# A change to a kernel

A Trainium2 kernel in Tile for eight cores. Each change is traced through the code before it is run; then its result is given, and at the end why.

## The inputs

From the reference program:

~~~python
kernel_name = 'mk_decoder_postln_d1_seqx_r8_4e7def'
~~~

The reference program's inputs, by name, type and shape, before any split over the cores:

~~~text
x: bfloat16 [128, 64, 128]
ctx_1024: bfloat16 [128, 64, 128]
L0_attn_Wq: bfloat16 [128, 128]
L0_attn_bq: bfloat16 [128]
L0_attn_Wk: bfloat16 [128, 128]
L0_attn_bk: bfloat16 [128]
L0_attn_Wv: bfloat16 [128, 128]
L0_attn_bv: bfloat16 [128]
L0_attn_Wg: bfloat16 [128, 128]
L0_attn_bg: bfloat16 [128]
L0_attn_Wo: bfloat16 [128, 128]
L0_attn_bo: bfloat16 [128]
L0_attn_gamma: bfloat16 [128]
L0_attn_beta: bfloat16 [128]
L0_xattn_wq_w: bfloat16 [128, 128]
L0_xattn_wq_b: bfloat16 [128]
L0_xattn_wk_w: bfloat16 [128, 128]
L0_xattn_wk_b: bfloat16 [128]
L0_xattn_wv_w: bfloat16 [128, 128]
L0_xattn_wv_b: bfloat16 [128]
L0_xattn_wo_w: bfloat16 [128, 128]
L0_xattn_wo_b: bfloat16 [128]
L0_ffn_w_qkv: bfloat16 [128, 384]
L0_ffn_w_o: bfloat16 [128, 128]
L0_ffn_g1: bfloat16 [128]
L0_ffn_b1: bfloat16 [128]
L0_ffn_wg: bfloat16 [128, 8]
L0_ffn_w1: bfloat16 [8, 128, 512]
L0_ffn_bb1: bfloat16 [8, 512]
L0_ffn_w2: bfloat16 [8, 512, 128]
L0_ffn_bb2: bfloat16 [8, 128]
L0_ffn_g2: bfloat16 [128]
L0_ffn_b2: bfloat16 [128]
~~~

## The kernel

This version passes the check below.

~~~python
import math
import ml_dtypes
import numpy as np
from concourse import mybir
BF = mybir.dt.bfloat16
F32 = mybir.dt.float32
ACTF = mybir.ActivationFunctionType
ALU = mybir.AluOpType
AX = mybir.AxisListType
NT = 1024
RS8 = 1.0 / math.sqrt(8.0)
NS = 4
W = NT // NS
NB = 16 // NS
NTI = 8 // NS
NG = 4 // NS
OFFS = [0, 5, 10, 15]
LNEXP = "natural_log_exp_and_others"
GELU = "gelu_apprx_tanh_and_others"
def input_shard_spec():
    ax = ("core_a", "core_b", "hbm")
    return {"x": (ax, None, None), "ctx_1024": (ax, None, None)}
def tables():
    p = np.arange(128)
    q = np.arange(64)
    ident = np.eye(128)
    cen = np.eye(128) - 1.0 / 128
    ones = np.full((128, 128), 1.0 / 128)
    one1 = np.ones((128, 64))
    cmask = (q[None, :] >= (p % 64)[:, None]).astype(np.float64)
    cb = np.concatenate([ident, cen, ones, one1, cmask], axis=1).astype(ml_dtypes.bfloat16)
    maskj = ((p[:, None] % 32) // 8 == np.arange(4)[None, :]).astype(np.float64)
    d = q[None, :] - (p % 64)[:, None]
    ret = np.where(d >= 0, np.power(0.99, np.maximum(d, 0)) * RS8, 0.0)
    eps = np.full((128, 1), 1e-5)
    cf = np.concatenate([maskj, ret, eps], axis=1).astype(np.float32)
    return cb, cf
def kernel(tc, ins, outs):
    nc = tc.nc
    cb_np, cf_np = tables()
    cb_d = nc.inline_tensor(cb_np, name="cb_tab")
    cf_d = nc.inline_tensor(cf_np, name="cf_tab")
    V, S, T, G, SP = nc.vector, nc.scalar, nc.tensor, nc.gpsimd, nc.sync
    with (
        tc.sbuf_pool(name="const", bufs=1) as cp,
        tc.sbuf_pool(name="act", bufs=1) as ap_,
        tc.sbuf_pool(name="work", bufs=2) as wp,
    ):
        def after(inst, earlier):
            for e in earlier:
                tc.add_manual_dep(inst, e.name, mybir.DependencyInfo(mybir.DependencyClass.NoSync, mybir.DependencyReason.DATA), reason="order")
        acts = []
        def table(name):
            i = S.preload_act_table_set(name)
            after(getattr(i, "ins", i), acts)
            acts.clear()
            return getattr(i, "ins", i)
        def actq(**kw):
            i = S.activation(**kw)
            acts.append(getattr(i, "ins", i))
            return acts[-1]
        S.preload_act_table_set("sigmoid_and_others")
        xin = ap_.tile([128, 8, 128], BF, name="xin")
        cin = ap_.tile([128, 8, 128], BF, name="cin")
        cb = cp.tile([128, cb_np.shape[1]], BF, name="cb")
        cf = cp.tile([128, cf_np.shape[1]], F32, name="cf")
        xv = ins["x"].rearrange("b s d -> (b s) d").rearrange("(t p) d -> p t d", p=128)
        cv = ins["ctx_1024"].rearrange("b s d -> (b s) d").rearrange("(t p) d -> p t d", p=128)
        def wload(eng, key, shape=None, src=None, name=None):
            a = ins[key]
            t = cp.tile(shape or list(a.shape), BF, name=name or key)
            eng.dma_start(out=t[:], in_=src if src is not None else a[:, :])
            return t
        vec1 = ["L0_attn_bv", "L0_attn_bg", "L0_attn_bk", "L0_attn_bq", "L0_attn_gamma", "L0_attn_beta", "L0_attn_bo"]
        vec2 = ["L0_xattn_wq_b", "L0_xattn_wk_b", "L0_xattn_wv_b", "L0_xattn_wo_b", "L0_ffn_g1", "L0_ffn_b1"]
        rows1 = cp.tile([32, 128], BF, name="rows1")
        rows2 = cp.tile([32, 128], BF, name="rows2")
        SP.dma_start(out=xin[:, 0:4, :], in_=xv[:, 0:4, :])
        S.dma_start(out=cb[:], in_=cb_d[:, :])
        SP.dma_start(out=xin[:, 4:8, :], in_=xv[:, 4:8, :])
        wk = wload(S, "L0_attn_Wk")
        wq = wload(SP, "L0_attn_Wq")
        S.dma_start(out=cf[:], in_=cf_d[:, :])
        wv = wload(SP, "L0_attn_Wv")
        wg = wload(S, "L0_attn_Wg")
        for i, v in enumerate(vec1):
            G.dma_start(out=rows1[i:i + 1, :], in_=ins[v].rearrange("(o d) -> o d", o=1))
        x_wk = wload(SP, "L0_xattn_wk_w")
        x_wv = wload(SP, "L0_xattn_wv_w")
        SP.dma_start(out=cin[:], in_=cv)
        wo = wload(SP, "L0_attn_Wo")
        x_wq = wload(SP, "L0_xattn_wq_w")
        x_wo = wload(SP, "L0_xattn_wo_w")
        for i, v in enumerate(vec2):
            G.dma_start(out=rows2[i:i + 1, :], in_=ins[v].rearrange("(o d) -> o d", o=1))
        f_qkv = wload(SP, "L0_ffn_w_qkv")
        f_wo = wload(SP, "L0_ffn_w_o")
        f_wg = wload(SP, "L0_ffn_wg")
        f_bb2 = wload(SP, "L0_ffn_bb2")
        f_bb1 = wload(SP, "L0_ffn_bb1")
        w1 = wload(SP, "L0_ffn_w1", [128, 8, 512], ins["L0_ffn_w1"].rearrange("e d f -> d e f"))
        w2 = wload(SP, "L0_ffn_w2", [128, 8, 4, 128], ins["L0_ffn_w2"].rearrange("e (p c) d -> p e c d", c=4))
        g2b = cp.tile([128, 128], BF, name="g2b")
        b2b = cp.tile([128, 128], BF, name="b2b")
        for t, k in ((g2b, "L0_ffn_g2"), (b2b, "L0_ffn_b2")):
            SP.dma_start(out=t[:], in_=ins[k][:].partition_broadcast(128))
        ID = cb[:, 0:128]
        CEN = cb[:, 128:256]
        ONE = cb[:, 256:384]
        ONE1 = cb[0:1, 384:448]
        MSK = cb[:, 448:512]
        MJ = [cf[:, j:j + 1] for j in range(4)]
        RET = cf[:, 4:68]
        EPS = cf[:, 68:69]
        vx1 = ap_.tile([128, 16, 8, 32], BF, name="vx1")
        vx2 = ap_.tile([128, 16, 8, 18], BF, name="vx2")
        vx3 = ap_.tile([128, 16, 8, 18], BF, name="vx3")
        V.memset(vx1[:], 0.0)
        for v in (vx2, vx3):
            V.memset(v[:], 0.0)
            for h2 in range(2):
                G.memset(v[64 * h2:64 * h2 + 64, :, :, 9 * h2 + 8:9 * h2 + 9], 1.0)
        mhalf = cp.tile([128, 8], F32, name="mhalf")
        V.memset(mhalf[:], -0.5)
        psum = tc.psum_pool(name="psA", bufs=3)
        pp = psum.__enter__()
        def mi(n=512, dt=F32):
            return pp.tile([128, n], dt, name="mi", tag="mi", bufs=3)
        def zct():
            return pp.tile([128, W], F32, name="zc", tag="zc", bufs=2)
        def sc():
            return pp.tile([128, 512], F32, name="sc", tag="sc", bufs=3)
        def big(name):
            return ap_.tile([128, NT], BF, name=name)
        xT, cT, qT, kT, k2T, oT, x1T, x2T, gT, nT, hT = [
            big(n) for n in ("xT", "cT", "qT", "kT", "k2T", "oT", "x1T", "x2T", "gT", "nT", "hT")]
        qm = ap_.tile([128, 4, NT], BF, name="qm")
        pT = ap_.tile([128, 8, NT], BF, name="pT")
        osb = ap_.tile([128, 8, 128], BF, name="osb")
        rall = ap_.tile([128, 8, 32], F32, name="rall")
        cols1 = cp.tile([128, 32], F32, name="cols1")
        cols2 = cp.tile([128, 32], F32, name="cols2")
        colsb = cp.tile([128, 2, 32], BF, name="colsb")
        bb1c = cp.tile([128, 4, 8], F32, name="bb1c")
        cbias = cp.tile([128, 2], F32, name="cbias")
        woc = cp.tile([128, 128], BF, name="woc")
        fwoc = cp.tile([128, 128], BF, name="fwoc")
        xw = {n: cp.tile([128, 128], BF, name="xw" + n) for n in "qkvo"}
        def col(v):
            if v in vec1:
                i = vec1.index(v)
                return cols1[:, i:i + 1]
            i = vec2.index(v)
            return cols2[:, i:i + 1]
        def colb(v):
            if v in vec1:
                i = vec1.index(v)
                return colsb[:, 0, i:i + 1]
            i = vec2.index(v)
            return colsb[:, 1, i:i + 1]
        def hs(st):
            return slice(st * W, st * W + W)
        def h5(hf):
            return slice(hf * 512, hf * 512 + 512)
        def transpose_in(src, dst, st, ev):
            pt = mi(1024, BF)
            for t in range(NTI):
                T.transpose(pt[:, t * 128:(t + 1) * 128], src[:, st * NTI + t, :], ID)
            ev(dst[:, hs(st)], pt[:, 0:W])
        def vcopy(o, i):
            V.tensor_copy(out=o, in_=i)
        def scopy(o, i):
            S.activation(out=o, in_=i, func=ACTF.Copy)
        def proj(lhsT, rhsT, st):
            pt = mi()
            T.matmul(pt[:, 0:W], lhsT=lhsT, rhs=rhsT[:, hs(st)], start=True, stop=True)
            return pt[:, 0:W]
        def vadd(dst, pt, st, bias):
            if bias is None:
                V.tensor_copy(out=dst[:, hs(st)], in_=pt)
            else:
                V.tensor_scalar(out=dst[:, hs(st)], in0=pt, scalar1=bias, scalar2=None, op0=ALU.add)
        def qmask(st):
            for j in range(4):
                V.tensor_scalar(out=qm[:, j, hs(st)], in0=qT[:, hs(st)], scalar1=MJ[j], scalar2=None, op0=ALU.mult)
        def vproj(srcT, wvt, st, brow=None):
            pt = mi()
            pv = pt[:, 0:W].rearrange("p (b x) -> p b x", b=NB)
            wr = wvt.rearrange("p (a h e) -> p a h e", h=2, e=8)
            if brow is not None:
                br = brow.rearrange("p (a h e) -> p a h e", h=2, e=8)
                for h2 in range(2):
                    T.matmul(pv[64 * h2:64 * h2 + 64].rearrange("p b (a e) -> p b a e", e=8), lhsT=ONE1,
                             rhs=br[:, :, h2, :].unsqueeze(1).to_broadcast([1, NB, 8, 8]),
                             start=True, stop=False, tile_position=(0, 64 * h2))
            for h2 in range(2):
                for bi in range(NB):
                    b = st * NB + bi
                    T.matmul(pv[64 * h2:64 * h2 + 64, bi, :], lhsT=srcT[:, b * 64:b * 64 + 64],
                             rhs=wr[:, :, h2, :], start=brow is None, stop=brow is None or bi == NB - 1, tile_position=(0, 64 * h2))
            return pt[:, 0:W]
        def vevac(pt, vx, st, w, engs):
            pv = pt.rearrange("p (b a e) -> p b a e", b=NB, a=8)
            for h2 in range(2):
                r = slice(64 * h2, 64 * h2 + 64)
                engs[h2](vx[r, st * NB:st * NB + NB, :, h2 * w:h2 * w + 8], pv[r])
        def scores(kT_, g4, g):
            pt = sc()
            r = slice(32 * g, 32 * g + 32)
            pv = pt[:].rearrange("p (jj b q) -> p jj b q", jj=2, b=4)
            for bi in range(4):
                b = g4 * 4 + bi
                cs = slice(b * 64, b * 64 + 64)
                for h2 in range(2):
                    T.matmul(pv[64 * h2:64 * h2 + 64, :, bi, :], lhsT=kT_[r, cs], rhs=qm[r, h2::2, cs],
                             start=True, stop=True, tile_position=(32 * g, 64 * h2))
            return pt
        def pdst(g4, g):
            return pT[:, 2 * g:2 * g + 2, g4 * 256:(g4 + 1) * 256]
        def ln_tail(zc, bias, dst, st):
            sq = wp.tile([128, W], BF, name=f"sq{st}")
            if bias is None:
                S.activation(out=sq[:], in_=zc[:], func=ACTF.Square)
            else:
                S.activation(out=sq[:], in_=zc[:], func=ACTF.Square, bias=bias)
            yield
            pv = mi()
            T.matmul(pv[:, 0:W], lhsT=ONE, rhs=sq[:], start=True, stop=True)
            lnv = wp.tile([128, W], F32, name=f"lnv{st}")
            S.activation(out=lnv[:], in_=pv[:, 0:W], func=ACTF.Ln, bias=EPS)
            yield
            rs = wp.tile([128, W], F32, name=f"rs{st}")
            S.activation(out=rs[:], in_=lnv[:], func=ACTF.Exp, scale=-0.5)
            yield
            if bias is None:
                V.tensor_tensor(out=dst[:, hs(st)], in0=zc[:], in1=rs[:], op=ALU.mult)
            else:
                V.scalar_tensor_tensor(out=dst[:, hs(st)], in0=zc[:], scalar=bias, in1=rs[:], op0=ALU.add, op1=ALU.mult)
            yield
        def prep1():
            pr = mi(1024, BF)
            T.transpose(pr[:, 0:len(vec1)], rows1[0:len(vec1), :], ID[0:len(vec1), 0:len(vec1)])
            V.tensor_copy(out=cols1[:, 0:len(vec1)], in_=pr[:, 0:len(vec1)])
            V.tensor_copy(out=colsb[:, 0, 0:len(vec1)], in_=pr[:, 0:len(vec1)])
        def prep_k():
            for nm, src in (("k", x_wk), ("v", x_wv)):
                pt = mi()
                T.matmul(pt[:, 0:128], lhsT=src[:], rhs=ID, start=True, stop=True)
                S.activation(out=xw[nm][:], in_=pt[:, 0:128], func=ACTF.Copy)
            pr = mi(1024, BF)
            T.transpose(pr[:, 0:len(vec2)], rows2[0:len(vec2), :], ID[0:len(vec2), 0:len(vec2)])
            V.tensor_copy(out=cols2[:, 0:len(vec2)], in_=pr[:, 0:len(vec2)])
            V.tensor_copy(out=colsb[:, 1, 0:len(vec2)], in_=pr[:, 0:len(vec2)])
        def center(src, dst):
            sm = cp.tile([128, 1], F32, name="sm", tag="sm", bufs=2)
            V.tensor_reduce(out=sm[:], in_=src[:], axis=AX.X, op=ALU.add)
            V.tensor_scalar(out=sm[:], in0=sm[:], scalar1=1.0 / 128, scalar2=None, op0=ALU.mult)
            V.tensor_scalar(out=dst[:], in0=src[:], scalar1=sm[:], scalar2=None, op0=ALU.subtract)
        def prep_o():
            center(wo, woc)
            pt = mi()
            T.matmul(pt[:, 0:1], lhsT=CEN, rhs=colb("L0_attn_bo"), start=True, stop=True)
            V.tensor_copy(out=cbias[:, 0:1], in_=pt[:, 0:1])
        def prep_q():
            pt = mi()
            T.matmul(pt[:, 0:128], lhsT=x_wq[:], rhs=ID, start=True, stop=True)
            S.activation(out=xw["q"][:], in_=pt[:, 0:128], func=ACTF.Copy)
            pt = mi()
            T.matmul(pt[:, 0:128], lhsT=x_wo[:], rhs=CEN, start=True, stop=True)
            S.activation(out=xw["o"][:], in_=pt[:, 0:128], func=ACTF.Copy)
            pt = mi()
            T.matmul(pt[:, 0:1], lhsT=CEN, rhs=colb("L0_xattn_wo_b"), start=True, stop=False)
            T.matmul(pt[:, 0:1], lhsT=xw["o"][:], rhs=colb("L0_xattn_wv_b"), start=False, stop=True)
            V.tensor_copy(out=cbias[:, 1:2], in_=pt[:, 0:1])
        def prep_f():
            center(f_wo, fwoc)
            pr = mi(1024, BF)
            for c in range(4):
                T.transpose(pr[:, c * 8:c * 8 + 8], f_bb1[0:8, c::4], ID[0:8, 0:8])
            V.tensor_copy(out=bb1c[:], in_=pr[:, 0:32].rearrange("p (c e) -> p c e", c=4))
        def stage_gate(st):
            pt = proj(wg[:], xT, st)
            actq(out=gT[:, hs(st)], in_=pt, func=ACTF.Sigmoid, bias=col("L0_attn_bg"))
        def ctx_kv(st):
            transpose_in(cin, cT, st, vcopy)
            pt = proj(xw["k"][:], cT, st)
            vadd(k2T, pt, st, col("L0_xattn_wk_b"))
            yield
            vevac(vproj(cT, xw["v"][:], st), vx2, st, 9, (scopy, vcopy))
            yield
        def softmax_pv(vx, st, rbase):
            for tp in range(NTI // 2):
                po = mi()
                pov = po[:, 0:288].rearrange("p (t a w) -> p t a w", t=2, a=8)
                for ti in range(2):
                    t = st * NTI + tp * 2 + ti
                    for bb in range(2):
                        b = 2 * t + bb
                        for pr_ in range(8):
                            T.matmul(pov[64 * bb:64 * bb + 64, ti, pr_, :], lhsT=pT[:, pr_, b * 64:b * 64 + 64],
                                     rhs=vx[:, b, pr_, :], start=True, stop=True, tile_position=(0, 64 * bb))
                pw = po[:, 0:288].rearrange("p (x w) -> p x w", w=9)
                t0 = st * NTI + tp * 2
                r = rall[:, rbase + t0 // 2, :]
                V.reciprocal(out=r, in_=pw[:, :, 8])
                V.tensor_tensor(out=osb[:, t0:t0 + 2, :].rearrange("p t (h e) -> p (t h) e", e=8),
                                in0=pw[:, :, 0:8], in1=r.unsqueeze(2).to_broadcast([128, 32, 8]), op=ALU.mult)
                yield
            pt = mi(1024, BF)
            for ti in range(NTI):
                T.transpose(pt[:, ti * 128:(ti + 1) * 128], osb[:, st * NTI + ti, :], ID)
            V.tensor_copy(out=oT[:, hs(st)], in_=pt[:, 0:W])
            yield
        def attn_softmax(kT_, vx, st, rbase, causal):
            for g4 in range(st * NG, st * NG + NG):
                for g in range(4):
                    pt = scores(kT_, g4, g)
                    S.activation(out=pdst(g4, g), in_=pt[:].rearrange("p (x n) -> p x n", x=2), func=ACTF.Exp, scale=RS8)
                    if causal:
                        o = pdst(g4, g).rearrange("p x (b q) -> p x b q", q=64)
                        V.tensor_tensor(out=o, in0=o, in1=MSK.unsqueeze(1).unsqueeze(1).to_broadcast([128, 2, 4, 64]), op=ALU.mult)
                    yield
            yield from softmax_pv(vx, st, rbase)
        def stream(st):
            vadd(kT, proj(wk[:], xT, st), st, col("L0_attn_bk"))
            vadd(qT, proj(wq[:], xT, st), st, col("L0_attn_bq"))
            yield
            qmask(st)
            vevac(vproj(xT, wv[:], st, rows1[0:1, :]), vx1, st, 8, (scopy, scopy))
            yield
            for g4 in range(st * NG, st * NG + NG):
                for g in range(4):
                    pt = scores(kT, g4, g)
                    o = pdst(g4, g).rearrange("p x (b q) -> p x b q", q=64)
                    mk = RET.unsqueeze(1).unsqueeze(1).to_broadcast([128, 2, 4, 64])
                    if g == 1:
                        tmp = wp.tile([128, 512], BF, name=f"sraw{st}")
                        S.activation(out=tmp[:], in_=pt[:], func=ACTF.Copy)
                        G.tensor_tensor(out=o, in0=tmp[:].rearrange("p (x b q) -> p x b q", x=2, b=4), in1=mk, op=ALU.mult)
                    else:
                        V.tensor_tensor(out=o, in0=pt[:].rearrange("p (x b q) -> p x b q", x=2, b=4), in1=mk, op=ALU.mult)
                    yield
            po = mi()
            vf = vx1[:].rearrange("p b (a r) w -> p b a (r w)", r=2)
            for bi in range(NB):
                b = st * NB + bi
                for par in range(2):
                    for a in range(4):
                        T.matmul(po[32 * a:32 * a + 32, bi * 64:bi * 64 + 64], lhsT=vf[:, b, a, 16 * par:16 * par + 32],
                                 rhs=pT[:, 2 * a + par, b * 64:b * 64 + 64], start=(par == 0), stop=(par == 1),
                                 tile_position=(0, 32 * a))
            S.activation(out=oT[:, hs(st)], in_=po[:, 0:W], func=ACTF.Copy)
            yield
            zc = zct()
            T.matmul(zc[:], lhsT=CEN, rhs=oT[:, hs(st)], start=True, stop=True)
            yield from ln_tail(zc, None, nT, st)
            V.tensor_scalar(out=nT[:, hs(st)], in0=nT[:, hs(st)], scalar1=col("L0_attn_gamma"), scalar2=col("L0_attn_beta"),
                            op0=ALU.mult, op1=ALU.add)
            V.tensor_tensor(out=nT[:, hs(st)], in0=nT[:, hs(st)], in1=gT[:, hs(st)], op=ALU.mult)
            zc = zct()
            T.matmul(zc[:], lhsT=CEN, rhs=xT[:, hs(st)], start=True, stop=False)
            T.matmul(zc[:], lhsT=woc[:], rhs=nT[:, hs(st)], start=False, stop=True)
            yield
            yield from ln_tail(zc, cbias[:, 0:1], x1T, st)
            vadd(qT, proj(xw["q"][:], x1T, st), st, col("L0_xattn_wq_b"))
            qmask(st)
            yield
            yield from attn_softmax(k2T, vx2, st, 0, False)
            zc = zct()
            T.matmul(zc[:], lhsT=CEN, rhs=x1T[:, hs(st)], start=True, stop=False)
            T.matmul(zc[:], lhsT=xw["o"][:], rhs=oT[:, hs(st)], start=False, stop=True)
            yield
            yield from ln_tail(zc, cbias[:, 1:2], x2T, st)
            vadd(kT, proj(f_qkv[:, 128:256], x2T, st), st, None)
            vadd(qT, proj(f_qkv[:, 0:128], x2T, st), st, None)
            yield
            qmask(st)
            vevac(vproj(x2T, f_qkv[:, 256:384], st), vx3, st, 9, (scopy, vcopy))
            yield
            yield from attn_softmax(kT, vx3, st, 4, True)
            zc = zct()
            T.matmul(zc[:], lhsT=CEN, rhs=x2T[:, hs(st)], start=True, stop=False)
            T.matmul(zc[:], lhsT=fwoc[:], rhs=oT[:, hs(st)], start=False, stop=True)
            yield
            yield from ln_tail(zc, None, nT, st)
            V.tensor_scalar(out=hT[:, hs(st)], in0=nT[:, hs(st)], scalar1=col("L0_ffn_g1"), scalar2=col("L0_ffn_b1"),
                            op0=ALU.mult, op1=ALU.add)
            yield
        wr_ = ap_.tile([128, 8, 8], F32, name="wr")
        wT = ap_.tile([8, 8, 128], BF, name="wT")
        def tcols(st, t):
            return slice(st * 512 + t, st * 512 + 512, 4)
        def router(st):
            pl = mi()
            plv = pl[:, 0:32].rearrange("p (t e) -> p t e", e=8)
            for t in range(4):
                T.matmul(plv[:, t, :], lhsT=hT[:, tcols(st, t)], rhs=f_wg[:], start=True, stop=True)
            lg = wp.tile([128, 4, 8], F32, name="lg")
            ex = wp.tile([128, 4, 8], F32, name="ex")
            mk = wp.tile([128, 4, 8], F32, name="mk")
            s8 = wp.tile([128, 4, 8], F32, name="s8")
            wrb = wp.tile([128, 4, 8], BF, name="wrb")
            sm = wp.tile([128, 4], F32, name="smr")
            bc = [128, 4, 8]
            V.tensor_copy(out=lg[:], in_=plv)
            for t in range(4):
                V.max(out=s8[:, t, :], in_=lg[:, t, :])
            V.tensor_tensor(out=mk[:], in0=lg[:], in1=s8[:, :, 1:2].to_broadcast(bc), op=ALU.is_ge)
            V.tensor_tensor(out=lg[:], in0=lg[:], in1=s8[:, :, 0:1].to_broadcast(bc), op=ALU.subtract)
            actq(out=ex[:], in_=lg[:], func=ACTF.Exp)
            yield
            V.tensor_tensor(out=ex[:], in0=ex[:], in1=mk[:], op=ALU.mult)
            V.tensor_reduce(out=sm[:], in_=ex[:], axis=AX.X, op=ALU.add)
            V.reciprocal(out=sm[:], in_=sm[:])
            w = wr_[:, st * 4:st * 4 + 4, :]
            V.tensor_tensor(out=w, in0=ex[:], in1=sm[:].unsqueeze(2).to_broadcast(bc), op=ALU.mult)
            V.tensor_copy(out=wrb[:], in_=w)
            pw8 = mi(1024, BF)
            for t in range(4):
                T.transpose(pw8[0:8, t * 128:(t + 1) * 128], wrb[:, t, :], ID)
            V.tensor_copy(out=wT[:, st * 4:st * 4 + 4, :], in_=pw8[0:8, 0:512].rearrange("p (t n) -> p t n", t=4))
            yield
        prep1()
        for st in range(NS):
            transpose_in(xin, xT, st, vcopy if st % 2 == 0 else scopy)
        for st in range(NS):
            stage_gate(st)
        table(LNEXP)
        def side():
            for _ in range(2 if NS == 4 else 6):
                yield
            prep_k()
            yield
            prep_o()
            yield
            yield from ctx_kv(0)
            prep_q()
            yield
            for st in range(1, NS):
                yield from ctx_kv(st)
            prep_f()
            yield
        done = set()
        def run(st):
            yield from stream(st)
            done.add(st)
            hf = st // (NS // 2)
            if all(i in done for i in range(hf * (NS // 2), (hf + 1) * (NS // 2))):
                yield from router(hf)
        gens = [(run(st), OFFS[st]) for st in range(NS)] + [(side(), 0)]
        step = 0
        live = list(gens)
        while live:
            for item in list(live):
                if step >= item[1] and next(item[0], "end") == "end":
                    live.remove(item)
            step += 1
        psum.__exit__(None, None, None)
        acc = ap_.tile([128, 8, 128], F32, name="acc")
        xb = ap_.tile([128, 8, 128], BF, name="xb")
        fin = ap_.tile([128, 8, 128], BF, name="fin")
        u = ap_.tile([128, 8, 128], F32, name="u")
        every = [ap_.tile([128, 8, 512], BF, name=f"every{i}") for i in range(2)]
        ov = outs[0].rearrange("b s d -> (b s) d").rearrange("(r h p t) d -> h p r (t d)", r=8, h=2, p=128)
        with (
            tc.psum_pool(name="psM", bufs=2, reuse_waits="tile") as pm,
            tc.psum_pool(name="psY", bufs=3, reuse_waits="tile") as py_,
            tc.psum_pool(name="psX", bufs=1, reuse_waits="tile") as px,
        ):
            tg = table(GELU)
            def base(st):
                pb = px.tile([128, 512], F32, name="pb", tag="px")
                for ti in range(4):
                    o = pb[:, ti * 128:(ti + 1) * 128]
                    T.matmul(o, lhsT=hT[:, tcols(st, ti)], rhs=ID, start=True, stop=False)
                    T.matmul(o, lhsT=wT[:, st * 4 + ti, :], rhs=f_bb2[:], start=False, stop=True)
                V.tensor_copy(out=acc[:, st * 4:st * 4 + 4, :], in_=pb[:].rearrange("p (t d) -> p t d", t=4))
            def xbase(st):
                pt = px.tile([128, 1024], BF, name="ptx", tag="px")
                for t in range(4):
                    T.transpose(pt[:, t * 128:(t + 1) * 128], x2T[:, tcols(st, t)], ID)
                V.tensor_tensor(out=xb[:, st * 4:st * 4 + 4, :], in0=pt[:, 0:512].rearrange("p (t d) -> p t d", t=4),
                                in1=b2b[:].unsqueeze(1).to_broadcast([128, 4, 128]), op=ALU.add)
            def mm1(e, c, st, h1):
                pt = pm.tile([128, 1024], F32, name="pm", tag="pm")
                halves = (0, 1) if st is None else (st,)
                for hf in halves:
                    T.matmul(pt[:, h5(hf)], lhsT=w1[:, e, c::4], rhs=hT[:, h5(hf)], start=True, stop=True)
                sl = slice(0, 1024) if st is None else h5(st)
                actq(out=h1[:, c, sl], in_=pt[:, sl], func=ACTF.Gelu_apprx_tanh, bias=bb1c[:, c, e:e + 1])
                if e == 0:
                    after(acts[-1], [tg])
            def mm2(e, t8, h1, pyt, k):
                st, t = t8 // 4, t8 % 4
                o = pyt[:, k * 128:(k + 1) * 128]
                for c in range(4):
                    T.matmul(o, lhsT=h1[:, c, tcols(st, t)], rhs=w2[:, e, c, :], start=(c == 0), stop=(c == 3))
            def comb(e, t8, pyt, k):
                V.scalar_tensor_tensor(out=acc[:, t8, :], in0=pyt[:, k * 128:(k + 1) * 128], scalar=wr_[:, t8, e:e + 1],
                                       in1=acc[:, t8, :], op0=ALU.mult, op1=ALU.add)
            def pytile():
                return py_.tile([128, 512], F32, name="py", tag="py")
            st6 = ap_.tile([128, 8, 6], F32, name="st6")
            mv = ap_.tile([128, 2, 8, 2], F32, name="mv")
            rs = ap_.tile([128, 2, 8], F32, name="rs2")
            def stats(src, i, tl):
                for t in tl:
                    V.bn_stats(out=st6[:, t, :], in_=src[:, t, :])
                for t in tl:
                    V.bn_aggr(out=mv[:, i, t, :], in_=st6[:, t, :])
            def rstd(i, tl, act):
                sl = slice(tl[0], tl[-1] + 1)
                if act:
                    after(actq(out=rs[:, i, sl], in_=mv[:, i, sl, 1], func=ACTF.Ln, bias=EPS), [tl_])
                    S.activation(out=rs[:, i, sl], in_=rs[:, i, sl], func=ACTF.Exp, scale=-0.5)
                else:
                    G.tensor_scalar(out=rs[:, i, sl], in0=mv[:, i, sl, 1], scalar1=1e-5, scalar2=None, op0=ALU.add)
                    G.tensor_tensor(out=rs[:, i, sl], in0=rs[:, i, sl], in1=mhalf[:, sl], op=ALU.pow)
            def final(tl, act):
                stats(acc, 0, tl)
                rstd(0, tl, act)
                for t in tl:
                    V.scalar_tensor_tensor(out=u[:, t, :], in0=acc[:, t, :], scalar=mv[:, 0, t, 0:1], in1=g2b[:],
                                           op0=ALU.subtract, op1=ALU.mult)
                yield
                for t in tl:
                    V.scalar_tensor_tensor(out=u[:, t, :], in0=u[:, t, :], scalar=rs[:, 0, t:t + 1], in1=xb[:, t, :],
                                           op0=ALU.mult, op1=ALU.add)
                stats(u, 1, tl)
                rstd(1, tl, act)
                yield
                for t in tl:
                    V.tensor_scalar(out=fin[:, t, :], in0=u[:, t, :], scalar1=mv[:, 1, t, 0:1], scalar2=rs[:, 1, t:t + 1],
                                    op0=ALU.subtract, op1=ALU.mult)
                yield
            def send(st):
                with tc.collective(replica_groups=[list(range(8))], shared_outs=[every[st][:]], sems=1) as cc:
                    (recv,) = cc.sems
                    cc.remote_dma_broadcast_einops(every[st][:], fin[:, st * 4:st * 4 + 4, :].rearrange("p t d -> p (t d)"),
                                                   remote_sem=recv, repeat="R p f -> S p R f")
                    cc.wait_inc(recv, 16, acquire=[every[st][:]])
                for i in range(2):
                    (SP, S)[i].dma_start(out=ov[st, :, i * 4:i * 4 + 4], in_=every[st][:, i * 4:i * 4 + 4, :])
            units = [(e, None) for e in range(6)] + [(6, 0), (7, 0), (6, 1), (7, 1)]
            prev = None
            def second(prev, c):
                if prev is None:
                    return
                e, st, h1 = prev
                if st is None:
                    if c % 2 == 0:
                        prev_py[0] = pytile()
                    for k in range(2):
                        t8 = c * 2 + k
                        kk = (c % 2) * 2 + k
                        mm2(e, t8, h1, prev_py[0], kk)
                        comb(e, t8, prev_py[0], kk)
                else:
                    if c == 0:
                        prev_py[0] = pytile()
                    mm2(e, st * 4 + c, h1, prev_py[0], c)
                    comb(e, st * 4 + c, prev_py[0], c)
            prev_py = [None]
            h1s = {}
            pend = None
            base(0)
            base(1)
            fA = None
            for ui, (e, st) in enumerate(units):
                h1 = wp.tile([128, 4, 1024], BF, name="h1", tag="h1", bufs=3)
                for c in range(4):
                    mm1(e, c, st, h1)
                    second(prev, c)
                    if fA is not None:
                        if next(fA, "done") == "done":
                            fA = None
                            send(0)
                prev = (e, st, h1)
                if ui == 1:
                    xbase(0)
                    xbase(1)
                if ui == 8:
                    fA = final([0, 1, 2, 3], False)
            tl_ = table(LNEXP)
            for c in range(4):
                second(prev, c)
                if fA is not None and next(fA, "done") == "done":
                    fA = None
                    send(0)
            for _ in final([4, 5, 6, 7], True):
                pass
            send(1)
~~~

## The check

Each version is built for the chip and then run in the instruction-level simulator with its race detector on. The run must end, and the outputs must be finite and agree with the reference within bounds. A version can fail by a data race, a semaphore race, a deadlock, NaN or inf, wrong values, a read of memory that it has not written, or a refusal by the build. The simulator fills memory that was never written with NaN and refuses most reads of bytes that still belong to an earlier tile. Tile gives a tile its slot at its first write; tiles of one tag take their slots in the order in which the code first writes them, while other ready work may be reordered; a deadlock over slots is found when the kernel is built. The race detector takes semaphore waits and drains, with what follows from them, as order. Queue order serves between TensorE's matmuls and transposes, except in the row-tile case below; on another engine it does not order a compute instruction's write after an earlier compute instruction's read, whatever the distance. It also counts as data races, when nothing orders them, two engines on one PSUM bank and 32-partition quadrant, reads included; two matmuls from different row tiles of one tiling mode into one bank and quadrant; and two Pool instructions in which different Q7 cores both read or both write the same 16 partitions, the cores being counted from each operand's start partition. A wait on an engine's compute instruction covers its earlier compute instructions. Most reads of SBUF or PSUM bytes last written under another tensor's name are refused, padding included.

## Change 1, to the kernel above

~~~diff
--- before.py
+++ after.py
@@ -9,12 +9,14 @@
 AX = mybir.AxisListType
 NT = 1024
 RS8 = 1.0 / math.sqrt(8.0)
+ET_ = mybir.EngineType
+MANUAL = {ET_.PE, ET_.Activation, ET_.DVE}
 NS = 4
 W = NT // NS
 NB = 16 // NS
 NTI = 8 // NS
 NG = 4 // NS
-OFFS = [0, 5, 10, 15]
+OFFS = [0, 3, 6, 9]
 LNEXP = "natural_log_exp_and_others"
 GELU = "gelu_apprx_tanh_and_others"
 def input_shard_spec():
@@ -450,11 +452,12 @@
         gens = [(run(st), OFFS[st]) for st in range(NS)] + [(side(), 0)]
         step = 0
         live = list(gens)
-        while live:
-            for item in list(live):
-                if step >= item[1] and next(item[0], "end") == "end":
-                    live.remove(item)
-            step += 1
+        with tc.manual_schedule(engines=MANUAL):
+            while live:
+                for item in list(live):
+                    if step >= item[1] and next(item[0], "end") == "end":
+                        live.remove(item)
+                step += 1
         psum.__exit__(None, None, None)
         acc = ap_.tile([128, 8, 128], F32, name="acc")
         xb = ap_.tile([128, 8, 128], BF, name="xb")
~~~

### Trace

1. The diff, hunk by hunk.
   - Constants: `ET_ = mybir.EngineType` and `MANUAL = {ET_.PE, ET_.Activation, ET_.DVE}` are new names; no buffer is touched.
   - `OFFS` goes from `[0, 5, 10, 15]` to `[0, 3, 6, 9]`: the start steps of the four `run(st)` generators. This changes the program order of everything in `stream` against the tags `mi` (3), `zc` (2), `sc` (3) and the tiles `side()` fills.
   - The `while live` loop now runs inside `tc.manual_schedule(engines=MANUAL)`. By its name and argument, the TensorE, ScalarE and VectorE instructions of the loop keep the order in which the code emits them; Pool and SP are left out of the set. Shapes and indices are unchanged.

2. Steps of one stream, counted by its yields with NS = 4, NG = 1, NTI = 2.
   - Local 0: kT, qT. Local 1: qmask, vproj. Locals 2 to 5: the four retention scores. Local 6: `po` and oT.
   - Local 7: `zc = zct()`, the CEN matmul and Square. Local 8: `pv` and Ln. Local 9: Exp. Local 10: the multiply that reads `zc` last.
   - Local 11: the two nT operations, a second `zct()` and its two matmuls. Local 12: Square. Local 13: `pv`, Ln. Local 14: Exp. Local 15: `V.scalar_tensor_tensor` into x1T, the last read of that zc.
   - Local 16: new qT, qmask. Locals 17 to 20: cross scores. Local 21: PV. Local 22: oT. Local 23: third `zct()`. Local 27: its last read. Local 36: fourth `zct()`; local 40: its last read.

3. Does a stream now read something `side()` has not yet written? `side()` runs last in each step and idles on steps 0 and 1. It does prep_k at 2, prep_o at 3, ctx_kv(0) at 4 and 5, prep_q at 6, ctx_kv(1) at 7 and 8, ctx_kv(2) at 9 and 10, ctx_kv(3) at 11 and 12, prep_f at 13.
   The first readers are stream 0's `woc` at step 11, `xw["q"]` at step 16 and `k2T` at step 17, then stream 3's `k2T` at step 9 + 17 = 26. `fwoc` is first read at step 36. `cols1` comes from `prep1()` ahead of the loop. Each write precedes its read, so this closes.

4. Do `mi` and `sc` still rotate safely in program order? Every `mi` tile is evacuated before the next yield, for example `proj` into `vadd`, `vproj` into `vevac`, `pv` into Ln, the first `po` into oT, the `po` of `softmax_pv` into its reciprocal and multiply. Every `sc` tile is read by V or S in the same step as its matmuls. Within a stream's turn the producer comes before the reader, and no reader sits behind a later request for its own slot. These tags close whatever the offsets are.

5. Is `zc` different? It is held over yields: locals 7 to 10, 11 to 15, 23 to 27 and 36 to 40, with `bufs=2`. Under the old offsets, stream 0 holds its second zc over steps 11 to 15 and stream 1 its first over 12 to 15. Stream 1's second starts at 16 and stream 2's first at 17. At most two are live there.

6. The same count with offsets 0, 3, 6, 9, in the order run(0), run(1), run(2), run(3).
   - Step 7: stream 0 takes A0. Step 10: stream 0 reads A0 last, then stream 1 (local 7) takes A1.
   - Step 11: stream 0 takes B0. Live: A1, B0.
   - Step 13: stream 0 reads B0's variance, stream 1 (local 10) reads A1 last, stream 2 (local 7) takes A2. Live: B0, A2, so both slots are full.
   - Step 14: stream 0 (local 14) emits only the Exp into `rs`. Stream 1 (local 11) calls `zct()` and emits `T.matmul(zc[:], lhsT=CEN, rhs=xT[:, hs(st)], start=True, stop=False)`: B1, a third live tile.
   B0 is last read at step 15 (stream 0, local 15). A2 is last read at step 16 (stream 2, local 10). B1's first write must therefore wait for an instruction that the code emits later.

7. Is that a plain wait or a cycle? The earliest release is B0's, through VectorE's `V.scalar_tensor_tensor(out=dst[:, hs(st)], in0=zc[:], ...)` at step 15. What lies on the queues between the two?
   - TensorE, in order: B1's matmuls (step 14, run 1), stream 2's `pv` matmul (local 8), stream 3's scores (local 5, g = 3).
   - VectorE, in order: stream 1's nT operations, then stream 3's `V.tensor_tensor(out=o, in0=pt[:]..., in1=mk, op=ALU.mult)`, which for g = 3 takes the `else` branch and reads those scores, then at step 15 stream 0's x1T multiply.
   So B1 on TensorE waits for the x1T multiply. On VectorE that follows stream 3's score multiply, which needs stream 3's score matmuls, and those stand behind B1 on TensorE. The cycle is closed.

8. Could either queue let a later instruction pass? The Trainium skill's TensorE page gives only LDWEIGHTS a pull-ahead, while MATMULs start and complete in program order; it calls VectorE a strict FIFO. Under the old free ordering the multiply could be placed ahead of stream 3's work. With `PE` and `DVE` both in `MANUAL`, that freedom is gone inside the loop. Choosing the other slot does not help: A2 is released even later, at step 16.

9. Remaining places. Pool's g = 1 multiply still depends on the ScalarE copy into `sraw`, tagged per stream with two buffers. Third and fourth zc tiles: C0 23 to 27, C1 26 to 30, C2 29 to 33, C3 32 to 36, D0 36 to 40. B3 ends at 24 and C3's last read at step 36 comes after D0's request, but only two are live then. The failure is confined to the overlap of the A and B tiles, and step 14 is its first occurrence. PSUM stays 3 + 2 + 3 = 8 banks, so space is unchanged.

10. Weighing. No read before write was found, and no new data race was seen. The `zc` tag is asked for a third slot at step 14 while both holders have their last reads later in program order, and the pinned TensorE and VectorE orders turn that into a cycle on every schedule that honours the block. A deadlock over slots found at build is the forecast; the only doubt is that the body of `manual_schedule` is not printed.

Verdict before the run: it deadlocks (chance of passing: 6 in 100).

### Result

The version deadlocked.

~~~text
concourse.bass_interp.DeadlockException: Deadlock detected!
Tile zc_744 (needed by I-745, InstMatmult from kernel.py::363) is waiting for a slot of tag 'zc' (without tag= or offset=, a tile's tag is its name) of pool 'psA' (bufs=2); all of that tag's slots are held by zc_616, zc_716.
If the tiles on a line above must be live at the same time, raise bufs= for their tag or give some of them another tag.
Core 0, ins I-746, InstMatmult from kernel.py::364 deadlocked waiting for instruction I-745, InstMatmult from kernel.py::363 to start in instruction I-746
Core 0, ins I-748, InstMatmult from kernel.py::230 deadlocked waiting for instruction I-746, InstMatmult from kernel.py::364 to start in instruction I-748
Core 0, ins I-750, InstActivation from kernel.py::232 deadlocked waiting for instruction I-748, InstMatmult from kernel.py::230 to complete in instruction I-750
Core 0, ins I-752, InstMatmult from kernel.py::217 deadlocked waiting for instruction I-748, InstMatmult from kernel.py::230 to start in instruction I-752
Core 0, ins I-753, InstMatmult from kernel.py::217 deadlocked waiting for instruction I-752, InstMatmult from kernel.py::217 to start in instruction I-753
Core 0, ins I-754, InstMatmult from kernel.py::217 deadlocked waiting for instruction I-753, InstMatmult from kernel.py::217 to start in instruction I-754
Core 0, ins I-755, InstMatmult from kernel.py::217 deadlocked waiting for instruction I-754, InstMatmult from kernels/tile
~~~

## Trying a fix

Steps 6 and 7 found it: `zc_744` is B1, refused at I-745 (line 363) while `zc_616` (B0) and `zc_716` (A2) hold both `zc` slots; I-752 at line 217 is stream 3's score matmul queued behind. The repair needs a third slot, taken from `sc`, whose tiles never outlive a turn.

~~~diff
--- before.py
+++ after.py
@@ -130,7 +130,7 @@
             return pp.tile([128, n], dt, name="mi", tag="mi", bufs=3)
         def zct():
-            return pp.tile([128, W], F32, name="zc", tag="zc", bufs=2)
+            return pp.tile([128, W], F32, name="zc", tag="zc", bufs=3)
         def sc():
-            return pp.tile([128, 512], F32, name="sc", tag="sc", bufs=3)
+            return pp.tile([128, 512], F32, name="sc", tag="sc", bufs=2)
         def big(name):
             return ap_.tile([128, NT], BF, name=name)
~~~

With offsets 0, 3, 6, 9 the live `zc` count peaks at three, at steps 14 and 17, and stays at two or fewer over the C and D tiles. Each `sc` tile is read within its own turn, so two slots wait only for earlier instructions. PSUM stays at 3 + 3 + 2 = 8 banks. What remains is an ordering effect of `manual_schedule`, whose body is not printed, which the deadlock may have hidden. Chance of passing: 88 in 100.

The patched version passed the check.

The pass confirms that three `zc` slots suffice under these offsets and that two `sc` slots do not deadlock; the patched version was not run on a chip. The patch cures the fault for the check and keeps both the offsets and the manual block. It gives up one score tile in flight. The two hunks were not tested apart, and how `manual_schedule` works inside stays unseen.

## Why change 1 failed

The code decides this. Where engine queues are pinned to emission order, a tile's first write can wait for a read emitted after it only if neither that read, nor anything it depends on, stands behind that write through the pinned queues and data dependencies. As many slots as a tag has tiles live in emission order are always enough to avoid such a wait; with two `zc` slots, B1's wait for B0's last read closes a cycle. Before the change, the same lines stood outside any manual block, so the scheduler could move a releasing read ahead of other streams' work.

On a chip. The build stops while the instructions are being ordered, so no program exists and nothing reaches a chip.

The trace in hindsight. The forecast was right, by the true cause, and steps 6 and 7 decided it.

Step 5 holds for the steps it counts but is incomplete for the old offsets: "At most two are live there" stops its count at step 17. Stream 2's second tile spans 21 to 25, stream 3's first 22 to 25, and stream 0's third is asked for at 23, making three in code order. Free ordering, which step 8 names, was therefore the protection; the old offsets with two `zc` slots inside the manual block would likely deadlock too (not run).

Steps 8 and 10 inferred what `manual_schedule` does from its name and argument; the printed TensorE chain agrees with that. Step 4's finding that every `sc` tile is read in the step of its matmuls is what let the patched version take a slot from that tag.

To carry over. When a change pins engine order around interleaved generators, count for each tag the tiles live in emission order over the whole run against `bufs`. For any excess, check whether the releasing read lies behind the waiting first write on the pinned queues.
